# A change to a kernel

A Trainium2 kernel in Tile. Each change is traced through the code before it is run; then its result is given, and at the end why.

## The inputs

From the reference program:

~~~python
kernel_name = 'mk_xattn_ffn_d2_seqx_r8_df4a0a'
~~~

The reference program's inputs, by name, type and shape:

~~~text
x: float32 [64, 64, 128]
ctx_768: float32 [64, 64, 96]
mask_BxS_bf1: bool [64, 64]
mask_BxS2_bf1: bool [64, 64]
L0_xattn_Wq: float32 [128, 128]
L0_xattn_Wk: float32 [96, 128]
L0_xattn_Wv: float32 [96, 128]
L0_xattn_W_film_in: float32 [128, 256]
L0_xattn_b_film_in: float32 [256]
L0_xattn_W_film_out: float32 [128, 256]
L0_xattn_b_film_out: float32 [256]
L0_xattn_g_norm_in: float32 [128]
L0_xattn_b_norm_in: float32 [128]
L0_xattn_g_norm_out: float32 [128]
L0_xattn_b_norm_out: float32 [128]
L0_xattn_g_ffn: float32 [128]
L0_xattn_b_ffn: float32 [128]
L0_xattn_W1: float32 [128, 512]
L0_xattn_b1: float32 [512]
L0_xattn_W2: float32 [512, 128]
L0_xattn_b2: float32 [128]
L0_xattn_log_dt: float32 [128]
L0_xattn_A_re: float32 [128, 64]
L0_xattn_A_im: float32 [128, 64]
L0_xattn_C_re: float32 [128, 64]
L0_xattn_C_im: float32 [128, 64]
L0_xattn_D_skip: float32 [128]
L0_xattn_mod_gate: float32 []
L0_ffn_rw1: float32 [128, 512]
L0_ffn_rb1: float32 [512]
L0_ffn_rw2: float32 [512, 8]
L0_ffn_rb2: float32 [8]
L0_ffn_ew1: float32 [8, 128, 512]
L0_ffn_eb1: float32 [8, 512]
L0_ffn_ew2: float32 [8, 512, 128]
L0_ffn_eb2: float32 [8, 128]
L1_xattn_Wq: float32 [128, 128]
L1_xattn_bq: float32 [128]
L1_xattn_Wk: float32 [96, 128]
L1_xattn_bk: float32 [128]
L1_xattn_Wv: float32 [96, 128]
L1_xattn_bv: float32 [128]
L1_xattn_Wo: float32 [128, 128]
L1_xattn_bo: float32 [128]
L1_xattn_scale: float32 [1]
L1_ffn_Wg: float32 [8, 128]
L1_ffn_W1: float32 [8, 256, 128]
L1_ffn_b1: float32 [8, 256]
L1_ffn_A1: float32 [8, 16, 128]
L1_ffn_B1: float32 [8, 256, 16]
L1_ffn_W2: float32 [8, 128, 256]
L1_ffn_b2: float32 [8, 128]
L1_ffn_A2: float32 [8, 16, 256]
L1_ffn_B2: float32 [8, 128, 16]
L1_ffn_W3: float32 [8, 256, 128]
L1_ffn_b3: float32 [8, 256]
L1_ffn_A3: float32 [8, 16, 128]
L1_ffn_B3: float32 [8, 256, 16]
~~~

## The kernel

This version passes the check below. Parts that the changes do not touch are left out, as marked.

~~~python
import math
from contextlib import ExitStack
import numpy as np
import concourse.bass as bass
import concourse.tile as tile
from concourse import mybir
from concourse._compat import with_exitstack
# ... lines 8 to 13 stand in the diff
ALU = mybir.AluOpType
AX = mybir.AxisListType
PSUM = bass.MemoryType.PSUM
DRAM = bass.MemoryType.DRAM
P = 128
NT = 32
NG = 8
GT = 4
EPS = 1e-5
TAKEN = -3.0e38
MASKED = -1.0e30
# ... lines 25 to 30 stand in the diff
    ("log_dt", 1), ("D_skip", 1), ("g_ffn", 1), ("b_ffn", 1), ("b1", 4), ("rb1", 4),
    ("bq", 1), ("bk", 1), ("bv", 1), ("eb1", 32), ("lb1", 16), ("lb3", 16),
    ("A_re", 64), ("A_im", 64), ("C_re", 64), ("C_im", 64),
):
    PV[_n] = (_at, _w)
    _at += _w
NPV = _at
RV = {}
# ... lines 39 to 45 stand in the diff
NRV = _at
def bc(ap, axis, n):
    a = ap.unsqueeze(axis)
    shape = list(a.shape)
    shape[axis] = n
    return a.to_broadcast(shape)
def pipelined(stages, beside=()):
    todo, live, beside = list(stages), [], list(beside)
    end = object()
    while todo or live:
        if todo:
            live.append(todo.pop(0))
        live = [s for s in live if next(s, end) is not end]
        beside = [s for s in beside if next(s, end) is not end]
    for s in beside:
        for _ in s:
            pass
@with_exitstack
def fused_kernel(ctx: ExitStack, tc: tile.TileContext, d, out):
    nc = tc.nc
    V, A, G, T = nc.vector, nc.scalar, nc.gpsimd, nc.tensor
    cst = ctx.enter_context(tc.tile_pool(name="cst", bufs=1))
    wk = ctx.enter_context(tc.tile_pool(name="wk", bufs=2))
    sm = ctx.enter_context(tc.tile_pool(name="sm", bufs=3))
    pst = ctx.enter_context(tc.tile_pool(name="pst", bufs=2, space=PSUM))
    psm = ctx.enter_context(tc.tile_pool(name="psm", bufs=4, space=PSUM))
    pss = ctx.enter_context(tc.tile_pool(name="pss", bufs=2, space=PSUM))
    dram = ctx.enter_context(tc.tile_pool(name="dram", bufs=1, space=DRAM))
    def pt():
        return pst.tile([P, 512], F32, tag="t", name="pt")
    def pm():
        return psm.tile([P, 512], F32, tag="m", name="pm")
    def ps():
        return pss.tile([P, 512], F32, tag="s", name="ps")
    def w4(tag, **kw):
        return wk.tile([P, GT, P], F32, tag=tag, name=tag, **kw)
    x_v = d["x"].rearrange("(n p) c -> p n c", p=P)
    ctx_v = d["ctx"].rearrange("(n p) c -> p n c", p=P)
    out_v = out.rearrange("(n p) c -> p n c", p=P)
    X = []
    for g in range(NG):
        X.append(cst.tile([P, GT, P], F32, tag=f"X{g}", name=f"X{g}"))
    ctxT = [cst.tile([96, 512], F32, tag=f"ctxT{g}", name=f"ctxT{g}") for g in range(NG)]
    nc.sync.dma_start(X[0], x_v[:, 0:GT, :])
    pv = cst.tile([P, NPV], F32, name="pv")
    nc.sync.dma_start(pv, d["pv"])
    rv = cst.tile([P, NRV], F32, name="rv")
    nc.scalar.dma_start(rv, d["rv"].to_broadcast([P, NRV]))
    def col(name, i=0):
        a, _ = PV[name]
        return pv[:, a + i : a + i + 1]
    def cols(name):
        a, w = PV[name]
        return pv[:, a : a + w]
    def row(name):
        a, w = RV[name]
        return rv[:, a : a + w]
    def load(name, shape, src, eng=nc.sync):
        t = cst.tile(shape, F32, tag=name, name=name)
        eng.dma_start(t, src)
        return t
    Wq0 = load("Wq0", [P, P], d["Wq0"])
    Wk0 = load("Wk0", [96, P], d["Wk0"])
    Wv0 = load("Wv0", [96, P], d["Wv0"])
    WF = load("WF", [P, 512], d["WF"])
    vm8 = cst.tile([P, NT, 64], U8, name="vm8")
    for b2 in range(2):
        nc.scalar.dma_start(
            vm8[64 * b2 : 64 * b2 + 64],
            bc(d["vmask"].rearrange("(n two) g -> two n g", two=2)[b2], 0, 64),
        )
    tm8 = cst.tile([P, NT], U8, name="tm8")
    nc.scalar.dma_start(tm8, d["tmask"])
    W1 = load("W1", [P, 512], d["W1"])
    W2 = load("W2", [P, 4, P], d["W2"].rearrange("(c p) e -> p c e", p=P))
    rw1 = load("rw1", [P, 512], d["rw1"])
    rw2 = load("rw2", [P, 4, E8], d["rw2"].rearrange("p (c e) -> p c e", e=E8))
    Wq1 = load("Wq1", [P, P], d["Wq1"])
    Wk1 = load("Wk1", [96, P], d["Wk1"])
# ... lines 125 to 131 stand in the diff
    G.memset(ones, 1.0)
    mhalf = cst.tile([P, GT], F32, name="mhalf")
    G.memset(mhalf, -0.5)
    tri = cst.tile([P, P], F32, name="tri")
    G.affine_select(
        out=tri, in_=ones, compare_op=ALU.is_gt, fill=0.0, base=0, pattern=[[1, P]], channel_multiplier=-1
    )
    I2 = cst.tile([P, 64], F32, name="I2")
    V.tensor_tensor(I2, ident[:, 0:64], ident[:, 64:128], ALU.add)
    def block_mask(name, width, n):
        m = cst.tile([P, n], F32, tag=name, name=name)
        G.affine_select(
            out=m, in_=ones[:, 0:n], compare_op=ALU.is_ge, fill=0.0, base=0,
            pattern=[[-width, n]], channel_multiplier=1,
        )
        G.affine_select(
            out=m, in_=m, compare_op=ALU.is_ge, fill=0.0, base=width - 1,
            pattern=[[width, n]], channel_multiplier=-1,
        )
        return m
    m32 = block_mask("m32", 32, 4)
    m64 = block_mask("m64", 64, 2)
    m8 = block_mask("m8", 8, 16)
    mh = cst.tile([P, 4], F32, name="mh")
# ... lines 156 to 161 stand in the diff
    mg = row("mod_gate")
    V.tensor_scalar(WF, WF, mg, None, ALU.mult)
    fb = cst.tile([P, 512], F32, name="fb")
    V.tensor_scalar(fb[:, 0:256], row("bf_in"), mg, None, ALU.mult)
# ... lines 166 to 178 stand in the diff
            V.bn_stats(st[:, j, :], src[:, j, :])
        mv = keep if keep is not None else sm.tile([P, GT, 2], F32, tag="mv", name="mv")
        for j in range(GT):
            V.bn_aggr(mv[:, j, :], st[:, j, :])
        ve = sm.tile([P, GT], F32, tag="ve", name="ve")
        G.tensor_scalar(ve, mv[:, :, 1], EPS, None, ALU.add)
        G.tensor_tensor(mv[:, :, 1], ve, mhalf, ALU.pow)
        return mv
    def ln_apply(dst, src, mv):
        for j in range(GT):
            V.tensor_scalar(dst[:, j, :], src[:, j, :], mv[:, j, 0:1], mv[:, j, 1:2], ALU.subtract, ALU.mult)
# ... lines 190 to 196 stand in the diff
    stat = [big.tile([P, GT, 2], F32, tag=f"stat{g}", name=f"stat{g}") for g in range(NG)]
    cT = [big.tile([P, 512], F32, tag=f"cT{g}", name=f"cT{g}") for g in range(NG)]
    XC = [big.tile([P, P, 16], F32, tag=f"XC{h}", name=f"XC{h}") for h in range(2)]
    BT = big.tile([P, P, 64], F32, name="BT")
    def s4d_kernel():
        bt, x1 = BT.rearrange("p d l -> p (d l)"), XC[1].rearrange("p d n -> p (d n)")
        place = {}
        def s(tag, n=64, parts=P):
            at = place.setdefault(tag, sum(-(-w // 64) * 64 for w in width.values()))
            width[tag] = n
            assert at + n <= 2048
            return x1[0:parts, at : at + n]
        width = {}
        def tt(o, a, b, op, eng=G):
            eng.tensor_tensor(o, a, b, op)
            return o
        Are, Aim, Cre, Cim = (cols(n) for n in ("A_re", "A_im", "C_re", "C_im"))
        ebase = s("ebase")
        G.memset(ebase, math.e)
        fix = 1.0 - math.log(float(np.float32(math.e)))
        def exp_to(o, x, n):
            t = s("exc", n)
            G.tensor_tensor(o, ebase[:, 0:n], x, ALU.pow)
            G.tensor_scalar(t, x, fix, 1.0, ALU.mult, ALU.add)
            G.tensor_tensor(o, o, t, ALU.mult)
        dt = s("dt", 1)
        exp_to(dt, col("log_dt"), 1)
# ... lines 224 to 228 left out
        yield
        V.reciprocal(q, q)
        V.tensor_scalar(q, q, 2.0, None, ALU.mult)
        are, th = s("are"), s("th")
        V.tensor_scalar(are, Are, dt, None, ALU.mult)
        V.tensor_scalar(th, Aim, dt, None, ALU.mult)
        er = s("er")
        exp_to(er, are, 64)
# ... lines 237 to 246 left out
        A.activation(sn, th, AF.Sin)
        A.activation(sh, th, AF.Sin, scale=0.5)
        yield
        cs = s("cs")
        tt(cs, sh, sh, ALU.mult)
        G.tensor_scalar(cs, cs, -2.0, 1.0, ALU.mult, ALU.add)
# ... lines 253 to 313 left out
        G.affine_select(
            out=flip, in_=flip, compare_op=ALU.not_equal, fill=1.0, base=-63,
            pattern=[[1, 127]], channel_multiplier=1,
# ... lines 317 to 329 left out
    wa = l0.enter_context(tc.tile_pool(name="wa", bufs=2))
    SC0 = 1.0 / float(np.sqrt(32).astype(np.float32))
    def attn0(g, pp, sh):
        if pp == 0:
# ... lines 334 to 337 left out
            mv = ln_stats(X[g], stat[g])
# ... lines 339 to 345 left out
            xT = wk.tile([P, 512], F32, tag="xT", name="xT")
# ... lines 347 to 375 left out
        mx = wa.tile([P, 8, 4, 8], F32, tag="mx", name="mx")
# ... lines 377 to 398 left out
        for b2 in range(2):
            A.activation(am2[:, :, b2, :], am, AF.Copy, scale=m64[:, b2 : b2 + 1])
        if pp == 0:
            mv = ln_stats(sh["xt"])
# ... lines 403 to 410 left out
        if pp == 0:
            sh["amT"] = wa.tile([P, 512], F32, tag="amT", name="amT")
        amT = sh["amT"]
        A.copy(amT[:, 256 * pp : 256 * pp + 256], t[:, 0:256])
        if pp == 0:
            return
        v = pm()
        for j in range(GT):
            T.matmul(v[:, j * P : (j + 1) * P], ctxT[g][:, j * P : (j + 1) * P], Wv0, start=True, stop=True)
        Vg = wa.tile([P, GT, P], F32, tag="Vg", name="Vg")
        A.copy(Vg.rearrange("p j c -> p (j c)"), v)
        c = pm()
        for j in range(GT):
            T.matmul(c[:, j * P : (j + 1) * P], Vg[:, j, :], amT[:, j * P : (j + 1) * P], start=True, stop=True)
        A.copy(cT[g], c)
        yield
# ... lines 427 to 436 left out
    def film(g, pp, which):
        f_ps = pm()
        for jj in range(2):
            j = 2 * pp + jj
            T.matmul(
# ... lines 442 to 444 left out
        f = wa.tile([P, 2, 256], F32, tag="f", name="f")
        V.tensor_tensor(
            f, f_ps.rearrange("p (j c) -> p j c", j=2), bc(fb[:, 256 * which : 256 * which + 256], 1, 2), ALU.add
        )
        return f
    def conv(h):
        for d0 in range(0, P, 32):
            for b2 in range(2):
                r = slice(64 * b2, 64 * b2 + 64)
                y = pm()
                for dd in range(32):
                    T.matmul(
                        y[r, dd * 16 : (dd + 1) * 16], BT[r, d0 + dd, :], XC[h][r, d0 + dd, :],
                        start=True, stop=True,
                    )
                A.copy(XC[h][r, d0 : d0 + 32, :].rearrange("p d n -> p (d n)"), y[r, :])
            yield
    def post0(g):
        xt = w4("xt")
        ln_apply(xt, X[g], stat[g])
        xs = w4("xl")
        n0 = (GT * g) % 16
        for pp in range(2):
            f = film(g, pp, 1)
            yv = XC[g // 4][:, :, n0 + 2 * pp : n0 + 2 * pp + 2].rearrange("p d n -> p n d")
            xp = xs[:, 2 * pp : 2 * pp + 2, :]
# ... lines 471 to 481 stand in the diff
        V.tensor_scalar(hT, t, col("g_ffn"), col("b_ffn"), ALU.mult, ALU.add)
        gl = wa.tile([P, 4, 512], F32, tag="big", name="gl")
        for c in range(4):
            h_ps = pm()
            T.matmul(h_ps, W1[:, c * P : (c + 1) * P], hT, start=True, stop=True)
            A.activation(gl[:, c, :], h_ps, AF.Gelu, bias=col("b1", c))
        yield
        o = pm()
        for j in range(GT):
            for c in range(4):
                T.matmul(
                    o[:, j * P : (j + 1) * P], gl[:, c, j * P : (j + 1) * P], W2[:, c, :],
                    start=(c == 0), stop=(c == 3),
                )
# ... lines 496 to 502 stand in the diff
        G.tensor_tensor(X[g], X[g], on, ALU.add)
    def convolutions():
        yield from s4d_kernel()
        shared[4]["free"] = True
        for h in range(2):
            while "done" not in shared[4 * h + 3]:
                yield
            yield from conv(h)
    shared = [{} for _ in range(NG)]
    pipelined(
        [attn0(g, pp, shared[g]) for g in range(NG) for pp in range(2)]
        + [iter(()), iter(())] + [post0(g) for g in range(4)],
        [convolutions()],
    )
# ... lines 517 to 548 stand in the diff
        hr = we.tile([P, 4, 512], F32, tag="h", name="hr")
        for c in range(4):
            h_ps = pm()
            T.matmul(h_ps, rw1[:, c * P : (c + 1) * P], xT, start=True, stop=True)
            A.activation(hr[:, c, :], h_ps, AF.Relu, bias=col("rb1", c))
        yield
        l_ps = ps()
        for j in range(GT):
            for c in range(4):
                T.matmul(
                    l_ps[:, j * E8 : (j + 1) * E8], hr[:, c, j * P : (j + 1) * P], rw2[:, c, :],
                    start=(c == 0), stop=(c == 3),
                )
        lg = sm.tile([P, GT, E8], F32, tag="lg", name="lg")
        V.tensor_tensor(
            lg, l_ps[:, 0 : GT * E8].rearrange("p (j e) -> p j e", e=E8), bc(row("rb2"), 1, GT), ALU.add
# ... lines 565 to 571 stand in the diff
            V.tensor_tensor(cum[:, n0 + j + 1, :], cum[:, n0 + j, :], sel[:, j, :], ALU.add)
        p_ps = ps()
        T.matmul(p_ps[:, 0 : GT * E8], tri, sel.rearrange("p j e -> p (j e)"), start=True, stop=False)
        T.matmul(
            p_ps[:, 0 : GT * E8], ones, cum[:, n0:n1, :].rearrange("p j e -> p (j e)"), start=False, stop=True
        )
        po = sm.tile([P, 2, GT, E8], F32, tag="po", name="po")
        V.tensor_tensor(
            po, oh, bc(p_ps[:, 0 : GT * E8].rearrange("p (j e) -> p j e", e=E8), 1, 2), ALU.mult
# ... lines 581 to 597 stand in the diff
        for j in range(GT):
            V.max(mx[:, j, :], lg[:, j, :])
            V.max_index(ix[:, j, :], mx[:, j, :], lg[:, j, :])
        ef = sm.tile([P, 2, GT], F32, tag="ef", name="ef")
        V.tensor_copy(ef, ix[:, :, 0:2].rearrange("p j k -> p k j"))
        oh = sm.tile([P, 2, GT, E8], F32, tag="oh", name="oh")
# ... lines 604 to 621 stand in the diff
        yield
        h = we.tile([P, 4, 512], F32, tag="h", name="h")
        for c in range(4):
            h_ps = pm()
            T.matmul(h_ps, ew1[:, e, c * P : (c + 1) * P], dT, start=True, stop=True)
            if c % 2:
                V.tensor_scalar(h[:, c, :], h_ps, col("eb1", 4 * e + c), 0.0, ALU.add, ALU.max)
            else:
                A.activation(h[:, c, :], h_ps, AF.Relu, bias=col("eb1", 4 * e + c))
        yield
        o = pm()
        for j in range(4):
            for c in range(4):
                T.matmul(
                    o[:, j * P : (j + 1) * P], h[:, c, j * P : (j + 1) * P], ew2[:, e, c, :],
                    start=(c == 0), stop=(c == 3),
# ... lines 638 to 646 stand in the diff
        V.tensor_scalar(w[:, 0, :], w[:, 1, :], 1.0, None, ALU.add)
# ... lines 648 to 705 stand in the diff
            V.tensor_tensor(wv, u, wv, ALU.add)
    vmk = w1.tile([P, 8, 2, 8], F32, name="vmk")
    for a in range(2):
        V.tensor_copy(vmk[:, :, a, :], m64[:, a : a + 1].unsqueeze(2).to_broadcast([P, 8, 8]))
    smk = w1.tile([P, 4, 2, 2], F32, name="smk")
    for a in range(2):
        V.tensor_copy(smk[:, :, a, :], m64[:, a : a + 1].unsqueeze(2).to_broadcast([P, 4, 2]))
    Vz = [w1.tile([P, 8, 16, 9], F32, tag=f"Vz{i}", name=f"Vz{i}") for i in range(2)]
    for i in range(2):
        V.tensor_copy(
            Vz[i][:, :, :, 8], bc(vmk[:, :, :, 0].rearrange("p a b -> p (a b)"), 1, 8)
# ... lines 717 to 722 stand in the diff
            G.tensor_tensor(X[g], X[g], bc(row("bo"), 1, GT), ALU.add)
            k = pm()
            T.matmul(k, Wk1, ctxT[g], start=True, stop=True)
            kb = wf.tile([P, 512], F32, tag="kb", name="kb")
            A.activation(kb, k, AF.Identity, bias=col("bk"))
            t = to_features(xn)
            xT = wk.tile([P, 512], F32, tag="xT", name="xT")
            A.copy(xT, t)
            q = pm()
            T.matmul(q, Wq1, xT, start=True, stop=True)
            qb = wf.tile([P, 512], F32, tag="qb", name="qb")
            A.activation(qb, q, AF.Identity, bias=col("bq"))
            sh["Qz"] = Qz = wf.tile([P, 8, 4, 64], F32, tag="Qz", name="Qz")
            sh["Kz"] = Kz = wf.tile([P, 8, 4, 64], F32, tag="Kz", name="Kz")
            kv, qv = kb.rearrange("p (b k) -> p b k", k=64), qb.rearrange("p (b q) -> p b q", q=64)
            for i in range(4):
                A.activation(Kz[:, :, i, :], kv, AF.Copy, scale=mh[:, i : i + 1])
            for i in range(4):
                V.tensor_scalar(Qz[:, :, i, :], qv, rms[:, i : i + 1], None, ALU.mult)
        yield
        vz = Vz[g % 2]
        if j % 2 == 0:
            v = pm()
            for b in range(4):
                for i in range(2):
                    T.matmul(
# ... lines 749 to 757 left out
        for b in (2 * j, 2 * j + 1):
            s_ps = pm()
            for rr in range(2):
                T.matmul(
# ... lines 762 to 765 left out
            mxs = sm.tile([P, 8], F32, tag="mxs", name="mxs")
            V.tensor_reduce(mxs, sv, AX.X, ALU.max)
            e = wf.tile([P, 8, 64], F32, tag="e1", name="e1", bufs=4)
            V.tensor_tensor(e, sv, bc(mxs, 2, 64), ALU.subtract)
            A.activation(e, e, AF.Exp)
            es.append(e.rearrange("p h k -> p (h k)"))
        yield
        av = pss.tile([P, 2, 144], F32, tag="s", name="av")
        for bb in range(2):
            t = pt()
            for i in range(4):
                T.transpose(t[:, i * P : (i + 1) * P], es[bb][:, i * P : (i + 1) * P], ident)
            eT = wf.tile([P, 512], F32, tag="eT", name="eT")
            A.copy(eT, t)
            vb = vz[:, 2 * j + bb].rearrange("p (rr r2 hp h2) c -> p rr hp r2 (h2 c)", rr=2, r2=2, hp=2)
            for i in range(4):
                T.matmul(
# ... lines 783 to 785 left out
        yield
        a9 = av.rearrange("p b (h c) -> p (b h) c", c=9)
        rc = sm.tile([P, 2, 16], F32, tag="rc", name="rc")
        V.reciprocal(rc.rearrange("p b h -> p (b h)"), a9[:, :, 8])
        V.tensor_tensor(rc, rc, bc(smk.rearrange("p a b c -> p (a b c)"), 1, 2), ALU.mult)
        on = wf.tile([P, 2, P], F32, tag="on", name="on")
        V.tensor_tensor(
            on.rearrange("p b (h c) -> p (b h) c", c=8), a9[:, :, 0:8],
            bc(rc.rearrange("p b h -> p (b h)"), 2, 8), ALU.mult,
        )
        yield
        o_ps = ps()
        for bb in range(2):
            T.matmul(o_ps[:, 64 * bb : 64 * bb + 64], on[:, bb, :], I2, start=True, stop=True)
        if j == 0:
            sh["oT"] = wf.tile([P, 512], F32, tag="oT", name="oT")
        oT = sh["oT"]
        A.activation(oT[:, j * P : (j + 1) * P], o_ps[:, 0:P], AF.Identity, bias=col("bv"))
        if j < GT - 1:
            return
        yield
        o = pm()
# ... lines 808 to 822 stand in the diff
        l_ps = ps()
        for j in range(GT):
# ... lines 825 to 875 stand in the diff
        "g_ffn": f(a0 + "g_ffn")[:, None], "b_ffn": f(a0 + "b_ffn")[:, None],
        "b1": chunks(f(a0 + "b1")), "rb1": chunks(f(f0 + "rb1")),
        "bq": f(a1 + "bq")[:, None], "bk": f(a1 + "bk")[:, None], "bv": f(a1 + "bv")[order][:, None],
        "eb1": chunks(f(f0 + "eb1").ravel()), "lb1": chunks(f(f1 + "b1").ravel()),
        "lb3": chunks(f(f1 + "b3").ravel()),
        "A_re": f(a0 + "A_re"), "A_im": f(a0 + "A_im"), "C_re": f(a0 + "C_re"), "C_im": f(a0 + "C_im"),
# ... lines 882 to 888 stand in the diff
    d = {
        "x": f("x").reshape(-1, P),
        "ctx": f("ctx_768").reshape(-1, 96),
        "tmask": f("mask_BxS_bf1").reshape(NT, P).T.view(np.uint8),
        "vmask": f("mask_BxS2_bf1").view(np.uint8),
        "pv": np.concatenate([vec[n] for n in PV], axis=1),
        "rv": np.concatenate([rows[n] for n in RV])[None, :],
        "Wq0": f(a0 + "Wq"), "Wk0": f(a0 + "Wk"), "Wv0": f(a0 + "Wv"),
        "WF": np.concatenate([f(a0 + "W_film_in"), f(a0 + "W_film_out")], axis=1),
# ... lines 898 to 915 stand in the diff
    import concourse.bacc as bacc
    from concourse.bass_utils import run_bass_kernel_spmd
    arrays = {f"in_{k}": v for k, v in _layout(inputs).items()}
    nc = bacc.Bacc("TRN2", target_bir_lowering=False, num_devices=1)
    d = {
        k[3:]: nc.dram_tensor(k, v.shape, mybir.dt.from_np(v.dtype), kind="ExternalInput").ap()
        for k, v in arrays.items()
    }
    out = nc.dram_tensor("out_0", (NT * P, P), F32, kind="ExternalOutput").ap()
    with tile.TileContext(nc) as tc:
        fused_kernel(tc, d, out)
    r = run_bass_kernel_spmd(nc, [arrays], core_ids=[0])
    return r.results[0]["out_0"].reshape(_SHAPE)
~~~

## The check

Each version is built for the chip and then run in the instruction-level simulator with its race detector on. The run must end, and the outputs must be finite and agree with the reference within bounds. A version can fail by a data race, a semaphore race, a deadlock, NaN or inf, wrong values, a read of memory that it has not written, or a refusal by the build. The simulator fills memory that was never written with NaN and refuses most reads of bytes that still belong to an earlier tile. Tile gives a tile its slot at its first write; tiles of one tag take their slots in the order in which the code first writes them, while other ready work may be reordered; a deadlock over slots is found when the kernel is built. The race detector takes semaphore waits and drains, with what follows from them, as order. Queue order serves between TensorE's matmuls and transposes, except in the row-tile case below; on another engine it does not order a compute instruction's write after an earlier compute instruction's read, whatever the distance. It also counts as data races, when nothing orders them, two engines on one PSUM bank and 32-partition quadrant, reads included; two matmuls from different row tiles of one tiling mode into one bank and quadrant; and two Pool instructions in which different Q7 cores both read or both write the same 16 partitions, the cores being counted from each operand's start partition. A wait on an engine's compute instruction covers its earlier compute instructions. Most reads of SBUF or PSUM bytes last written under another tensor's name are refused, padding included.

## Change 1, to the kernel above

~~~diff
--- before.py
+++ after.py
@@ -8,6 +8,7 @@
 from concourse.masks import make_identity
 F32 = mybir.dt.float32
 I32 = mybir.dt.int32
+BF16 = mybir.dt.bfloat16
 U32 = mybir.dt.uint32
 U8 = mybir.dt.uint8
 AF = mybir.ActivationFunctionType
@@ -25,6 +26,13 @@
 E8 = 8
 CAP = 512
 NSLOT = E8 * CAP
+NTOK = NT * P
+RW = 132
+DEST, WT, FLAG = P, P + 1, P + 2
+NOWHERE = 1 << 20
+REG = NTOK + P
+NT1 = 2 * NT + E8 - 1
+TB = 72
 PV = {}
 _at = 0
 for _n, _w in (
@@ -39,7 +47,7 @@
 _at = 0
 for _n, _w in (
     ("g_in", 128), ("b_in", 128), ("g_out", 128), ("b_out", 128), ("b2", 128), ("bo", 128),
-    ("eb2", 1024), ("bf_in", 256), ("bf_out", 256), ("rb2", 8), ("mod_gate", 1), ("scale", 1),
+    ("bf_in", 256), ("bf_out", 256), ("rb2", 8), ("mod_gate", 1), ("scale", 1),
 ):
     RV[_n] = (_at, _w)
     _at += _w
@@ -125,7 +133,6 @@
     Wv1 = load("Wv1", [96, P], d["Wv1"])
     Wo1 = load("Wo1", [P, P], d["Wo1"])
     WgT = load("WgT", [P, E8], d["WgT"])
-    lb2 = load("lb2", [E8, P], d["lb2"])
     ident = cst.tile([P, P], F32, name="ident")
     make_identity(nc, ident)
     ones = cst.tile([P, P], F32, name="ones")
@@ -156,6 +163,13 @@
     V.tensor_reduce(mh, m8.rearrange("p (r h) -> p h r", h=4), AX.X, ALU.add)
     iota8 = cst.tile([P, E8], F32, name="iota8")
     G.iota(iota8, pattern=[[1, E8]], base=0, channel_multiplier=0, allow_small_or_imprecise_dtypes=True)
+    tok = cst.tile([P, 2, NT], I32, name="tok")
+    G.iota(tok, pattern=[[NTOK, 2], [P, NT]], base=0, channel_multiplier=1)
+    empty = cst.tile([P, RW], F32, name="empty")
+    G.memset(empty, 0.0)
+    nowhere = cst.tile([P, 1], I32, name="nowhere")
+    G.memset(nowhere, NOWHERE)
+    V.tensor_copy(empty[:, DEST : DEST + 1].bitcast(I32), nowhere)
     tm4 = cst.tile([P, NT], F32, name="tm4")
     V.tensor_copy(tm4, tm8)
     V.tensor_scalar(tm4, tm4, 0.25, None, ALU.mult)
@@ -166,13 +180,19 @@
     V.tensor_scalar(fb[:, 256:512], row("bf_out"), mg, None, ALU.mult)
     V.tensor_scalar(fb[:, 0:128], fb[:, 0:128], 1.0, None, ALU.add)
     V.tensor_scalar(fb[:, 256:384], fb[:, 256:384], 1.0, None, ALU.add)
-    disp = dram.tile([NSLOT, P], F32, name="disp")
-    eo_d = dram.tile([NSLOT, P], F32, name="eo_d")
+    disp = dram.tile([NSLOT, RW], F32, name="disp")
+    nc.sync.dma_start(disp.rearrange("(p a) c -> p a c", p=P), bc(empty, 1, NSLOT // P))
+    Y0 = dram.tile([2 * NTOK, P], F32, name="Y0")
     zero = cst.tile([P, 512], F32, name="zero")
     G.memset(zero, 0.0)
     nc.sync.dma_start(
-        disp.rearrange("(p a b) c -> p a (b c)", p=P, b=4), bc(zero, 1, NSLOT // P // 4)
+        Y0.rearrange("(p a b) c -> p a (b c)", p=P, b=4), bc(zero, 1, 2 * NTOK // P // 4)
     )
+    D1 = dram.tile([E8 * REG + P, RW], F32, name="D1")
+    nc.scalar.dma_start(D1[E8 * REG : E8 * REG + P, :], empty)
+    Y1 = dram.tile([2 * NTOK, P], F32, name="Y1")
+    Y0_v = Y0.rearrange("(k n p) c -> p k n c", k=2, p=P)
+    Y1_v = Y1.rearrange("(k n p) c -> p k n c", k=2, p=P)
     def ln_stats(src, keep=None):
         st = sm.tile([P, GT, 6], F32, tag="st", name="st")
         for j in range(GT):
@@ -190,7 +210,7 @@
     def to_features(src):
         t = pt()
         for j in range(GT):
-            T.transpose(t[:, j * P : (j + 1) * P], src[:, j, :], ident)
+            T.transpose(t[:, j * P : (j + 1) * P], src[:, j, 0:P], ident)
         return t
     l0 = ExitStack()
     big = l0.enter_context(tc.tile_pool(name="big", bufs=1))
@@ -471,11 +491,11 @@
             V.tensor_tensor(xp, yv, f[:, :, 0:128], ALU.mult)
             V.tensor_tensor(xp, xp, f[:, :, 128:256], ALU.add)
         G.tensor_tensor(xs, xt, xs, ALU.add)
-        xtb = w4("xtb", bufs=3)
+        xtb = wa.tile([P, GT, P], F32, tag="xtb", name="xtb", bufs=3)
         G.tensor_tensor(xtb, xs, bc(row("b2"), 1, GT), ALU.add)
         mv = ln_stats(xs)
         yield
-        hn = w4("hn")
+        hn = wa.tile([P, GT, P], F32, tag="hn", name="hn")
         ln_apply(hn, xs, mv)
         t = to_features(hn)
         hT = wk.tile([P, 512], F32, tag="xT", name="hT")
@@ -496,7 +516,7 @@
         yield
         V.tensor_tensor(xtb, o.rearrange("p (j c) -> p j c", j=GT), xtb, ALU.add)
         mv = ln_stats(xtb)
-        on = w4("hn")
+        on = wa.tile([P, GT, P], F32, tag="hn", name="on")
         ln_apply(on, xtb, mv)
         G.tensor_tensor(on, on, bc(row("g_out"), 1, GT), ALU.mult)
         G.tensor_tensor(on, on, bc(row("b_out"), 1, GT), ALU.add)
@@ -517,32 +537,34 @@
     pipelined([post0(g) for g in range(4, NG)])
     l0.close()
     lw = ctx.enter_context(tc.tile_pool(name="lw", bufs=1))
-    W1e = lw.tile([P, E8, 256], F32, name="W1e")
-    W3e = lw.tile([P, E8, 256], F32, name="W3e")
+    WE = lw.tile([P, E8, 516], F32, name="WE")
+    W1e, W3e = WE[:, :, 0:256], WE[:, :, 256:512]
     W2e = lw.tile([P, E8, 2, P], F32, name="W2e")
     nc.sync.dma_start(W1e, d["lW1"].rearrange("p (e h) -> p e h", e=E8))
     nc.sync.dma_start(W3e, d["lW3"].rearrange("p (e h) -> p e h", e=E8))
+    V.tensor_copy(WE[:, :, 512:514], cols("lb1").rearrange("p (e c) -> p e c", c=2))
+    V.tensor_copy(WE[:, :, 514:516], cols("lb3").rearrange("p (e c) -> p e c", c=2))
     nc.sync.dma_start(W2e, d["lW2"].rearrange("p (e c h) -> p e c h", e=E8, c=2))
     l1 = ExitStack()
     ew = l1.enter_context(tc.tile_pool(name="ew", bufs=1))
     we = l1.enter_context(tc.tile_pool(name="we", bufs=2))
     ew1 = ew.tile([P, E8, 512], F32, name="ew1")
+    eb2 = ew.tile([P, E8 * P], F32, name="eb2")
+    nc.scalar.dma_start(eb2, d["eb2"].to_broadcast([P, E8 * P]))
     ew2 = ew.tile([P, E8, 4, P], F32, name="ew2")
     for e in range(E8):
         nc.sync.dma_start(ew1[:, e, :], d["ew1"][e])
         nc.sync.dma_start(ew2[:, e, :, :], d["ew2"][e].rearrange("(c p) k -> p c k", p=P))
-    ldif = ew.tile([P, NT], F32, name="ldif")
-    kept = ew.tile([P, 2, NT], F32, name="kept")
-    gidx = ew.tile([P, 2, NT], I32, name="gidx")
     sidx = ew.tile([P, 2, NT], I32, name="sidx")
     cum = ew.tile([P, NT + 1, E8], F32, name="cum")
     V.memset(cum[:, 0, :], 0.0)
     def route(g):
         n0, n1 = GT * g, GT * g + GT
         mv = ln_stats(X[g])
-        xn = we.tile([P, GT, P], F32, tag="xn", name="xn", bufs=5)
-        ln_apply(xn, X[g], mv)
-        t = to_features(xn)
+        xr = [we.tile([P, GT, RW], F32, tag=f"xr{k}", name=f"xr{k}", bufs=4) for k in range(2)]
+        ln_apply(xr[0][:, :, 0:P], X[g], mv)
+        G.tensor_copy(xr[1][:, :, 0:P], xr[0][:, :, 0:P])
+        t = to_features(xr[0])
         xT = wk.tile([P, 512], F32, tag="xT", name="xT")
         A.copy(xT, t)
         yield
@@ -565,7 +587,10 @@
         )
         yield
         mx, oh, ef = top2(lg)
-        V.tensor_tensor(ldif[:, n0:n1], mx[:, :, 1], mx[:, :, 0], ALU.subtract)
+        for k in range(2):
+            V.tensor_tensor(xr[k][:, :, WT], mx[:, :, 1], mx[:, :, 0], ALU.subtract)
+            V.memset(xr[k][:, :, FLAG : FLAG + 1], 1.0 - k)
+            V.tensor_copy(xr[k][:, :, DEST].bitcast(I32), tok[:, k, n0:n1])
         sel = sm.tile([P, GT, E8], F32, tag="sel", name="sel")
         V.tensor_tensor(sel, oh[:, 0], oh[:, 1], ALU.add)
         for j in range(GT):
@@ -581,17 +606,14 @@
         )
         pos = sm.tile([P, 2, GT], F32, tag="pos", name="pos")
         V.tensor_reduce(pos, po, AX.X, ALU.add)
-        V.tensor_scalar(kept[:, :, n0:n1], pos, float(CAP), None, ALU.is_lt)
         pc = sm.tile([P, 2, GT], F32, tag="pc", name="pc")
-        V.tensor_scalar(pc, pos, CAP - 1.0, None, ALU.min)
-        V.scalar_tensor_tensor(pc, ef, float(CAP), pc, ALU.mult, ALU.add)
-        V.tensor_copy(gidx[:, :, n0:n1], pc)
+        V.scalar_tensor_tensor(pc, ef, float(CAP), pos, ALU.mult, ALU.add)
         V.tensor_scalar(pos, pos, float(CAP), 65536.0, ALU.is_ge, ALU.mult)
         V.tensor_tensor(pos, pos, pc, ALU.add)
         V.tensor_copy(sidx[:, :, n0:n1], pos)
         for j in range(GT):
             for k in range(2):
-                scatter(xn[:, j, :], sidx[:, k, n0 + j : n0 + j + 1])
+                scatter(disp, xr[k][:, j, :], sidx[:, k, n0 + j : n0 + j + 1], NSLOT)
     def top2(lg):
         mx = sm.tile([P, GT, 8], F32, tag="mx8", name="mx8")
         ix = sm.tile([P, GT, 8], U32, tag="ix8", name="ix8")
@@ -604,18 +626,26 @@
         for k in range(2):
             V.tensor_tensor(oh[:, k], bc(iota8, 1, GT), bc(ef[:, k, :], 2, E8), ALU.is_equal)
         return mx, oh, ef
-    scattered = []
-    def scatter(rows, idx):
+    scattered = {}
+    def scatter(dst, rows, idx, n):
         q = G.indirect_dma_start(
-            out=disp[:, :], out_offset=bass.IndirectOffsetOnAxis(ap=idx, axis=0),
-            in_=rows, in_offset=None, bounds_check=NSLOT - 1, oob_is_err=False,
-        )
-        for o in scattered:
-            tc.declare_no_dep(q.ins, o.ins, reason="every slot is written by one token at most")
-        scattered.append(q)
+            out=dst[:, :], out_offset=bass.IndirectOffsetOnAxis(ap=idx, axis=0),
+            in_=rows, in_offset=None, bounds_check=n - 1, oob_is_err=False,
+        )
+        alone(dst, q)
+    def alone(dst, q):
+        for o in scattered.setdefault(dst.name, []):
+            tc.declare_no_dep(q.ins, o.ins, reason="the writes are to different rows")
+        scattered[dst.name].append(q)
     def expert(e):
-        dx = we.tile([P, 4, P], F32, tag="dx", name="dx")
+        dx = we.tile([P, 4, RW], F32, tag="dx", name="dx", bufs=4)
         nc.sync.dma_start(dx, disp[e * CAP : (e + 1) * CAP, :].rearrange("(s p) c -> p s c", p=P))
+        w = sm.tile([P, 2, 4], F32, tag="ew", name="ew")
+        A.activation(w[:, 0, :], dx[:, :, WT], AF.Exp)
+        V.tensor_scalar(w[:, 1, :], w[:, 0, :], 1.0, None, ALU.add)
+        V.reciprocal(w[:, 1, :], w[:, 1, :])
+        V.tensor_tensor(w[:, 0, :], w[:, 0, :], dx[:, :, FLAG], ALU.max)
+        V.tensor_tensor(w[:, 0, :], w[:, 0, :], w[:, 1, :], ALU.mult)
         t = to_features(dx)
         dT = wk.tile([P, 512], F32, tag="xT", name="dT")
         V.tensor_copy(dT, t)
@@ -638,9 +668,11 @@
                 )
         eo = we.tile([P, 4, P], F32, tag="eo", name="eo")
         V.tensor_tensor(
-            eo, o.rearrange("p (j c) -> p j c", j=4), bc(row("eb2")[:, e * P : (e + 1) * P], 1, 4), ALU.add
-        )
-        nc.sync.dma_start(eo_d[e * CAP : (e + 1) * CAP, :].rearrange("(s p) c -> p s c", p=P), eo)
+            eo, o.rearrange("p (j c) -> p j c", j=4), bc(eb2[:, e * P : (e + 1) * P], 1, 4), ALU.add
+        )
+        V.tensor_tensor(eo, eo, bc(w[:, 0, :], 2, P), ALU.mult)
+        for j in range(4):
+            scatter(Y0, eo[:, j, :], dx[:, j, DEST : DEST + 1].bitcast(I32), 2 * NTOK)
     def pair_weights(dif, n, pool):
         w = pool.tile([P, 2, n], F32, tag="pw", name="pw")
         A.activation(w[:, 1, :], dif, AF.Exp)
@@ -648,58 +680,41 @@
         V.reciprocal(w[:, 0, :], w[:, 0, :])
         V.tensor_tensor(w[:, 1, :], w[:, 1, :], w[:, 0, :], ALU.mult)
         return w
-    def combine(g, w):
-        for j in range(GT):
-            n = GT * g + j
-            for k in range(2):
-                ga = we.tile([P, P], F32, tag="ga", name="ga", bufs=8)
-                G.indirect_dma_start(
-                    out=ga, out_offset=None, in_=eo_d[:, :],
-                    in_offset=bass.IndirectOffsetOnAxis(ap=gidx[:, k, n : n + 1], axis=0),
-                    bounds_check=NSLOT - 1, oob_is_err=False,
-                )
-                V.scalar_tensor_tensor(X[g][:, j, :], ga, w[:, k, n : n + 1], X[g][:, j, :], ALU.mult, ALU.add)
     pipelined([route(g) for g in range(NG)])
     pipelined([expert(e) for e in range(E8)])
-    w = pair_weights(ldif, NT, ew)
-    V.tensor_tensor(w, w, kept, ALU.mult)
-    for g in range(NG):
-        combine(g, w)
     l1.close()
     rms = lw.tile([P, 4], F32, name="rms")
     V.tensor_scalar(rms, m32, row("scale"), None, ALU.mult)
     l2 = ExitStack()
+    wg = ctx.enter_context(tc.tile_pool(name="wg", bufs=2))
     wf = l2.enter_context(tc.tile_pool(name="wf", bufs=2))
     w1 = l2.enter_context(tc.tile_pool(name="wf1", bufs=1))
-    low = w1.tile([P, E8 * 384], F32, name="low")
-    lo = {}
-    for i, n in enumerate("132"):
-        at = 0
-        for m in "AB":
-            src = d["l" + m + n]
-            part = low[32 * i : 32 * i + 16, at : at + src.shape[1]]
-            nc.sync.dma_start(part, src)
-            lo[m + n] = part.rearrange("r (e k) -> r e k", e=E8)
-            at += src.shape[1]
     def merge():
         for e in range(0, E8, 2):
+            low = w1.tile([80, 2, 384], F32, tag="low", name="low", bufs=2)
+            lo = {}
+            for i, n in enumerate("132"):
+                part = low[32 * i : 32 * i + 16]
+                nc.sync.dma_start(part, d["lAB" + n].rearrange("r (e k) -> r e k", e=E8)[:, e : e + 2, :])
+                wa_ = 256 if n == "2" else 128
+                lo["A" + n], lo["B" + n] = part[:, :, 0:wa_], part[:, :, wa_:384]
             for W, a_, b_ in ((W1e, "A1", "B1"), (W3e, "A3", "B3")):
                 yield
                 u = pm()
                 for i in range(2):
                     T.matmul(
-                        u[:, 256 * i : 256 * i + 256], lo[a_][:, e + i, :], lo[b_][:, e + i, :],
+                        u[:, 256 * i : 256 * i + 256], lo[a_][:, i, :], lo[b_][:, i, :],
                         start=True, stop=True,
                     )
-                wv = W[:, e : e + 2, :].rearrange("p e h -> p (e h)")
-                V.tensor_tensor(wv, u, wv, ALU.add)
+                wv = W[:, e : e + 2, :]
+                V.tensor_tensor(wv, u.rearrange("p (e h) -> p e h", e=2), wv, ALU.add)
             yield
             u = pm()
             for i in range(2):
                 for c in range(2):
                     at = (2 * i + c) * P
                     T.matmul(
-                        u[:, at : at + P], lo["A2"][:, e + i, c * P : (c + 1) * P], lo["B2"][:, e + i, :],
+                        u[:, at : at + P], lo["A2"][:, i, c * P : (c + 1) * P], lo["B2"][:, i, :],
                         start=True, stop=True,
                     )
             wv = W2e[:, e : e + 2].rearrange("p e c h -> p (e c h)")
@@ -717,6 +732,10 @@
         )
     def attn1(g, j, sh):
         if j == 0:
+            for k in range(2):
+                y0 = wf.tile([P, GT, P], F32, tag="y0", name="y0")
+                nc.sync.dma_start(y0, Y0_v[:, k, GT * g : GT * g + GT, :])
+                G.tensor_tensor(X[g], X[g], y0, ALU.add)
             mv = ln_stats(X[g])
             xn = w4("xt")
             ln_apply(xn, X[g], mv)
@@ -808,15 +827,16 @@
         for i in range(GT):
             T.matmul(o[:, i * P : (i + 1) * P], oT[:, i * P : (i + 1) * P], Wo1, start=True, stop=True)
         V.tensor_tensor(X[g], o.rearrange("p (j c) -> p j c", j=GT), X[g], ALU.add)
-    shared = [{} for _ in range(NG)]
-    pipelined([attn1(g, j, shared[g]) for g in range(NG) for j in range(GT)], [merge()])
-    l2.close()
-    wg = ctx.enter_context(tc.tile_pool(name="wg", bufs=2))
-    def ffn1(g):
+    cum1 = lw.tile([P, NT + 1, E8], F32, name="cum1")
+    V.memset(cum1[:, 0, :], 0.0)
+    sidx1 = lw.tile([P, 2, NT], I32, name="sidx1")
+    def gate1(g):
+        n0, n1 = GT * g, GT * g + GT
         mv = ln_stats(X[g])
-        xn = w4("xt")
-        ln_apply(xn, X[g], mv)
-        t = to_features(xn)
+        xr = [wg.tile([P, GT, RW], F32, tag=f"xr{k}", name=f"xr{k}") for k in range(2)]
+        ln_apply(xr[0][:, :, 0:P], X[g], mv)
+        G.tensor_copy(xr[1][:, :, 0:P], xr[0][:, :, 0:P])
+        t = to_features(xr[0])
         xT = wk.tile([P, 512], F32, tag="xT", name="xT")
         A.copy(xT, t)
         yield
@@ -825,51 +845,146 @@
             T.matmul(l_ps[:, j * E8 : (j + 1) * E8], xT[:, j * P : (j + 1) * P], WgT, start=True, stop=True)
         lg = sm.tile([P, GT, E8], F32, tag="lg", name="lg")
         V.tensor_copy(lg, l_ps[:, 0 : GT * E8].rearrange("p (j e) -> p j e", e=E8))
-        mx, oh, _ = top2(lg)
+        mx, oh, ef = top2(lg)
         dif = sm.tile([P, GT], F32, tag="dif", name="dif")
         V.tensor_tensor(dif, mx[:, :, 1], mx[:, :, 0], ALU.subtract)
         w = pair_weights(dif, GT, sm)
-        V.tensor_tensor(oh, oh, bc(w, 3, E8), ALU.mult)
-        gate = sm.tile([P, GT, E8], F32, tag="gate", name="gate")
-        V.tensor_tensor(gate, oh[:, 0], oh[:, 1], ALU.add)
-        t = ps()
-        for j in range(GT):
-            T.transpose(t[0:E8, j * P : (j + 1) * P], gate[:, j, :], ident)
-        gT = wg.tile([E8, 512], F32, tag="gT", name="gT")
-        V.tensor_copy(gT, t[0:E8, :])
-        yield
-        b_ps = pm()
-        for j in range(GT):
-            T.matmul(b_ps[:, j * P : (j + 1) * P], gT[:, j * P : (j + 1) * P], lb2, start=True, stop=True)
-        V.tensor_tensor(X[g], b_ps.rearrange("p (j c) -> p j c", j=GT), X[g], ALU.add)
+        for k in range(2):
+            V.tensor_copy(xr[k][:, :, WT], w[:, k, :])
+            V.tensor_copy(xr[k][:, :, DEST].bitcast(I32), tok[:, k, n0:n1])
+            V.memset(xr[k][:, :, FLAG:RW], 0.0)
+        sel = sm.tile([P, GT, E8], F32, tag="sel", name="sel")
+        V.tensor_tensor(sel, oh[:, 0], oh[:, 1], ALU.add)
+        for j in range(GT):
+            V.tensor_tensor(cum1[:, n0 + j + 1, :], cum1[:, n0 + j, :], sel[:, j, :], ALU.add)
+        p_ps = ps()
+        T.matmul(p_ps[:, 0 : GT * E8], tri, sel.rearrange("p j e -> p (j e)"), start=True, stop=False)
+        T.matmul(
+            p_ps[:, 0 : GT * E8], ones, cum1[:, n0:n1, :].rearrange("p j e -> p (j e)"), start=False, stop=True
+        )
+        po = sm.tile([P, 2, GT, E8], F32, tag="po", name="po")
+        V.tensor_tensor(
+            po, oh, bc(p_ps[:, 0 : GT * E8].rearrange("p (j e) -> p j e", e=E8), 1, 2), ALU.mult
+        )
+        pos = sm.tile([P, 2, GT], F32, tag="pos", name="pos")
+        V.tensor_reduce(pos, po, AX.X, ALU.add)
+        V.scalar_tensor_tensor(sidx1[:, :, n0:n1], ef, float(REG), pos, ALU.mult, ALU.add)
+        for k in range(2):
+            for j in range(GT):
+                scatter(D1, xr[k][:, j, :], sidx1[:, k, n0 + j : n0 + j + 1], E8 * REG)
+    lb2 = lw.tile([1, E8 * P], F32, name="lb2")
+    nc.sync.dma_start(lb2, d["lb2"])
+    b2s = lw.tile([96, E8 * P], BF16, name="b2s")
+    G.memset(b2s, 0.0)
+    ones96 = lw.tile([96, P], BF16, name="ones96")
+    G.memset(ones96, 1.0)
+    for i in range(3):
+        part = b2s[32 * i : 32 * i + 1, :]
+        V.tensor_copy(part, lb2)
+        if i < 2:
+            V.tensor_tensor(lb2, lb2, part, ALU.subtract)
+    b2v = b2s.rearrange("p (e c) -> p e c", e=E8)
+    it8 = lw.tile([1, TB, E8], F32, name="it8")
+    G.iota(it8, pattern=[[1, TB], [0, E8]], base=0, channel_multiplier=0, allow_small_or_imprecise_dtypes=True)
+    itp = lw.tile([1, TB], F32, name="itp")
+    G.iota(itp, pattern=[[P, TB]], base=0, channel_multiplier=0, allow_small_or_imprecise_dtypes=True)
+    ire = lw.tile([1, E8], F32, name="ire")
+    G.iota(ire, pattern=[[REG, E8]], base=0, channel_multiplier=0, allow_small_or_imprecise_dtypes=True)
+    le8 = lw.tile([1, E8, E8], F32, name="le8")
+    G.affine_select(
+        out=le8, in_=bc(ones[0:1, 0:E8], 1, E8), compare_op=ALU.is_ge, fill=0.0, base=0,
+        pattern=[[1, E8], [-1, E8]], channel_multiplier=0,
+    )
+    te = lw.tile([1, TB], I32, name="te")
+    tr = lw.tile([1, TB], I32, name="tr")
+    def tables():
+        n_ps = ps()
+        T.matmul(n_ps[:, 0:E8], ones, cum1[:, NT, :], start=True, stop=True)
+        cnt = n_ps[0:1, 0:E8]
+        pr = lw.tile([1, E8], I32, name="pr")
+        V.tensor_tensor(pr, cnt, ire, ALU.add)
         for e in range(E8):
-            gg = wg.tile([P, 2, 512], F32, tag="gg", name="gg")
-            for c in range(2):
-                h1 = pm()
-                T.matmul(h1, W1e[:, e, c * P : (c + 1) * P], xT, start=True, stop=True)
-                h3 = pm()
-                T.matmul(h3, W3e[:, e, c * P : (c + 1) * P], xT, start=True, stop=True)
-                s1 = wg.tile([P, 512], F32, tag="s1", name="s1", bufs=3)
-                A.activation(s1, h1, AF.Silu, bias=col("lb1", 2 * e + c))
-                V.scalar_tensor_tensor(gg[:, c, :], h3, col("lb3", 2 * e + c), s1, ALU.add, ALU.mult)
-            y = pss.tile([P, 512], F32, tag="s", name="y")
-            for j in range(GT):
-                for c in range(2):
-                    T.matmul(
-                        y[:, j * P : (j + 1) * P], gg[:, c, j * P : (j + 1) * P], W2e[:, e, c, :],
-                        start=(c == 0), stop=(c == 1),
-                    )
-            yg = wg.tile([P, GT, P], F32, tag="yg", name="yg", bufs=3)
-            V.tensor_tensor(yg, y.rearrange("p (j c) -> p j c", j=GT), bc(gate[:, :, e], 2, P), ALU.mult)
-            G.tensor_tensor(X[g], X[g], yg, ALU.add)
+            r = nc.sync.value_load(pr[0:1, e : e + 1], min_val=e * REG, max_val=e * REG + NTOK)
+            alone(D1, nc.sync.dma_start(D1[bass.ds(r, P), :], empty))
+        tl = lw.tile([1, E8], F32, name="tl")
+        V.tensor_scalar(tl, cnt, 1.0 / P, 127.0 / 256.0, ALU.mult, ALU.add)
+        V.tensor_scalar(tl, tl, 12582912.0, None, ALU.add)
+        V.tensor_scalar(tl, tl, -12582912.0, None, ALU.add)
+        ts = lw.tile([1, E8, E8], F32, name="ts")
+        V.tensor_tensor(ts, le8, bc(tl, 1, E8), ALU.mult)
+        ce = lw.tile([1, E8], F32, name="ce")
+        V.tensor_reduce(ce, ts, AX.X, ALU.add)
+        past = lw.tile([1, TB, E8], F32, name="past")
+        V.tensor_tensor(past, it8, bc(ce, 1, TB), ALU.is_ge)
+        tf = lw.tile([1, TB], F32, name="tf")
+        V.tensor_reduce(tf, past, AX.X, ALU.add)
+        V.tensor_scalar(te, tf, E8 - 1.0, None, ALU.min)
+        V.tensor_scalar(tl, tl, -float(P), float(REG), ALU.mult, ALU.add)
+        V.tensor_tensor(past, past, bc(tl, 1, TB), ALU.mult)
+        V.tensor_reduce(tf, past, AX.X, ALU.add)
+        V.tensor_tensor(tf, tf, itp, ALU.add)
+        V.tensor_scalar(tr, tf, float(E8 * REG), None, ALU.min)
+    def ffn1(t):
+        at = nc.sync.value_load(tr[0:1, t : t + 1], min_val=0, max_val=E8 * REG)
+        dx = wh.tile([P, RW], F32, tag="dx1", name="dx1", bufs=6)
+        nc.sync.dma_start(dx, D1[bass.ds(at, P), :])
+        ev = V.value_load(te[0:1, t : t + 1], min_val=0, max_val=E8 - 1)
+        w = wh.tile([P, 516], F32, tag="w1", name="w1", bufs=4)
+        V.tensor_copy(w, WE[:, bass.ds(ev, 1), :].rearrange("p e h -> p (e h)"))
+        yield
+        x_ps = pt()
+        T.transpose(x_ps[:, 0:P], dx[:, 0:P], ident)
+        xT = wh.tile([P, P], F32, tag="xT1", name="xT1", bufs=3)
+        A.copy(xT, x_ps[:, 0:P])
+        yield
+        h = pm()
+        for c in range(4):
+            T.matmul(h[:, c * P : (c + 1) * P], w[:, c * P : (c + 1) * P], xT, start=True, stop=True)
+        s1 = wh.tile([P, 2, P], F32, tag="s1", name="s1", bufs=3)
+        gg = wh.tile([P, 2, P], F32, tag="gg", name="gg", bufs=3)
+        for c in range(2):
+            A.activation(s1[:, c, :], h[:, c * P : (c + 1) * P], AF.Silu, bias=w[:, 512 + c : 513 + c])
+            V.scalar_tensor_tensor(
+                gg[:, c, :], h[:, 256 + c * P : 384 + c * P], w[:, 514 + c : 515 + c], s1[:, c, :], ALU.add, ALU.mult
+            )
+        yield
+        ep = T.value_load(te[0:1, t : t + 1], min_val=0, max_val=E8 - 1)
+        y = ps()
+        T.matmul(y[:, 0:P], ones96, b2v[:, bass.ds(ep, 1), :], start=True, stop=False)
+        for c in range(2):
+            T.matmul(y[:, 0:P], gg[:, c, :], W2e[:, bass.ds(ep, 1), c, :], start=False, stop=(c == 1))
+        yo = wh.tile([P, P], F32, tag="yo", name="yo", bufs=4)
+        A.activation(yo, y[:, 0:P], AF.Copy, scale=dx[:, WT : WT + 1])
+        scatter(Y1, yo, dx[:, DEST : DEST + 1].bitcast(I32), 2 * NTOK)
+    def finish(g):
+        for k in range(2):
+            y1 = wh.tile([P, GT, P], F32, tag="y1", name="y1", bufs=4)
+            (nc.sync, nc.scalar)[k].dma_start(y1, Y1_v[:, k, GT * g : GT * g + GT, :])
+            V.tensor_tensor(X[g], X[g], y1, ALU.add)
         nc.sync.dma_start(out_v[:, GT * g : GT * g + GT, :], X[g])
-    pipelined([ffn1(g) for g in range(NG)])
+    shared = [{} for _ in range(NG)]
+    work = []
+    for g in range(NG):
+        work += [attn1(g, j, shared[g]) for j in range(GT)]
+        if g > 0:
+            work.append(gate1(g - 1))
+    work += [iter(()), iter(()), iter(()), gate1(NG - 1)]
+    pipelined(work, [merge()])
+    l2.close()
+    wh = ctx.enter_context(tc.tile_pool(name="wh", bufs=2))
+    tables()
+    pipelined([ffn1(t) for t in range(NT1)])
+    for g in range(NG):
+        finish(g)
 _SHAPE = (64, 64, 128)
 def _layout(i):
     f = lambda n: np.asarray(i[n])
     a0, f0, a1, f1 = "L0_xattn_", "L0_ffn_", "L1_xattn_", "L1_ffn_"
     def chunks(v):
         return v.reshape(-1, P).T
+    def low(a, b):
+        ab = [f(f1 + a).transpose(1, 0, 2), f(f1 + b).transpose(2, 0, 1)]
+        return np.concatenate(ab, axis=2).reshape(16, -1)
     order = np.arange(P).reshape(2, 2, 2, 2, 8).transpose(0, 2, 1, 3, 4).ravel()
     vec = {
         "log_dt": f(a0 + "log_dt")[:, None], "D_skip": f(a0 + "D_skip")[:, None],
@@ -882,7 +997,7 @@
     }
     rows = {
         "g_in": f(a0 + "g_norm_in"), "b_in": f(a0 + "b_norm_in"), "g_out": f(a0 + "g_norm_out"),
-        "b_out": f(a0 + "b_norm_out"), "b2": f(a0 + "b2"), "bo": f(a1 + "bo"), "eb2": f(f0 + "eb2").ravel(),
+        "b_out": f(a0 + "b_norm_out"), "b2": f(a0 + "b2"), "bo": f(a1 + "bo"),
         "bf_in": f(a0 + "b_film_in"), "bf_out": f(a0 + "b_film_out"), "rb2": f(f0 + "rb2"),
         "mod_gate": f(a0 + "mod_gate").reshape(1), "scale": f(a1 + "scale").reshape(1),
     }
@@ -898,18 +1013,13 @@
         "W1": f(a0 + "W1"), "W2": f(a0 + "W2"),
         "rw1": f(f0 + "rw1"),
         "rw2": f(f0 + "rw2").reshape(4, P, E8).transpose(1, 0, 2).reshape(P, -1),
-        "ew1": f(f0 + "ew1"), "ew2": f(f0 + "ew2"),
+        "ew1": f(f0 + "ew1"), "ew2": f(f0 + "ew2"), "eb2": f(f0 + "eb2").reshape(1, -1),
         "Wq1": f(a1 + "Wq"), "Wk1": f(a1 + "Wk"), "Wv1": f(a1 + "Wv"), "Wo1": f(a1 + "Wo")[order],
-        "WgT": f(f1 + "Wg").T, "lb2": f(f1 + "b2"),
+        "WgT": f(f1 + "Wg").T, "lb2": f(f1 + "b2").reshape(1, -1),
         "lW1": f(f1 + "W1").transpose(2, 0, 1).reshape(P, -1),
         "lW3": f(f1 + "W3").transpose(2, 0, 1).reshape(P, -1),
         "lW2": f(f1 + "W2").reshape(E8, P, 2, P).transpose(3, 0, 2, 1).reshape(P, -1),
-        "lA1": f(f1 + "A1").transpose(1, 0, 2).reshape(16, -1),
-        "lA2": f(f1 + "A2").transpose(1, 0, 2).reshape(16, -1),
-        "lA3": f(f1 + "A3").transpose(1, 0, 2).reshape(16, -1),
-        "lB1": f(f1 + "B1").transpose(2, 0, 1).reshape(16, -1),
-        "lB2": f(f1 + "B2").transpose(2, 0, 1).reshape(16, -1),
-        "lB3": f(f1 + "B3").transpose(2, 0, 1).reshape(16, -1),
+        "lAB1": low("A1", "B1"), "lAB2": low("A2", "B2"), "lAB3": low("A3", "B3"),
     }
     return {k: np.ascontiguousarray(v) for k, v in d.items()}
 def kernel(**inputs):
~~~

### Trace

1. The diff, hunk by hunk.
- Constants: `BF16`, `RW = 132`, `DEST, WT, FLAG` = 128, 129, 130, `REG` = 4224, `NT1` = 71, `TB` = 72. `eb2` leaves `rv`, and the `lb2` load moves.
- New `cst` tiles: `tok`, `empty`, `nowhere`.
- DRAM: `disp` becomes [4096, 132]. `Y0`, `D1` and `Y1` are new, and `eo_d` goes.
- `to_features` reads `src[:, j, 0:P]`. Tags `xtb` and `hn` move from `wk` to `wa`.
- `WE` [P, 8, 516] holds W1e, W3e and the biases. `eb2` is loaded into `ew`.
- `route`: tiles `xr0` and `xr1` [P, 4, 132], each scattered as whole rows.
- `expert`: forms the weight from `dx` and scatters into `Y0`. `combine` goes.
- `merge`: `low` is loaded per pair of experts. `attn1` adds `Y0`.
- New: `gate1`, `b2s`, `tables`, `ffn1(t)` with register offsets, and `finish`.
- `_layout` follows these changes.

2. The set-up tiles. `G.memset(empty, 0.0)` writes all 132 columns. `V.tensor_copy(empty[:, DEST : DEST + 1].bitcast(I32), nowhere)` then puts 2^20 into column 128, which is exact in fp32 and 4-byte aligned.
`tok[p, k, n]` = 4096k + 128n + p, at most 8191, inside the 8192 rows of `Y0`.
The fill of `disp` is 128 partitions by 32 rows, 4096 rows in all. The fill of `Y0` is 128 × 16 × 4 = 8192 rows. Both tensors are fully written before use.

3. Pools. `xtb` keeps `bufs=3`, and `hn` has two slots in `wa` as it had in `wk`, so the slot pattern of `post0` is unchanged. The definitions of most `wa` tiles are left out, so no SBUF total can be formed.
`wg` is entered on `ctx` before `wf` and `w1`, so `l2.close()` releases the two newest pools and `wh` opens after them.

4. Who writes each column of `xr[k]` in `route`? The tile is `we.tile([P, GT, RW], F32, tag=f"xr{k}", ..., bufs=4)`, columns 0 to 131.
- Columns 0 to 127: `ln_apply(xr[0][:, :, 0:P], X[g], mv)` and `G.tensor_copy(xr[1][:, :, 0:P], xr[0][:, :, 0:P])`.
- Column 129: `V.tensor_tensor(xr[k][:, :, WT], mx[:, :, 1], mx[:, :, 0], ALU.subtract)`.
- Column 130: `V.memset(xr[k][:, :, FLAG : FLAG + 1], 1.0 - k)`, which is the slice 130:131, one column.
- Column 128: `V.tensor_copy(xr[k][:, :, DEST].bitcast(I32), tok[:, k, n0:n1])`.
Column 131 is on none of these lines. The diff introduces `xr`, so every line that names it is printed, and no other write exists in `route`.

5. Who reads column 131? `to_features(xr[0])` reads `0:P` only. The scatter reads the whole row: `scatter(disp, xr[k][:, j, :], sidx[:, k, n0 + j : n0 + j + 1], NSLOT)` passes `in_=rows`, shape [128, 132], 528 bytes per partition.
First trip, g = 0, j = 0, k = 0: bytes 0 to 523 of the row are written, and bytes 524 to 527 are not.
At j = 3 the gap is bytes 2108 to 2111 of the 2112-byte tile.
For g = 0 to 3 each group takes a fresh slot of the four. For g = 4 to 7 a slot is reused, and the gap is still unwritten by any `xr` tile.

6. What do those bytes hold? `l0.close()` frees `big` and `wa` just before `lw`, `ew` and `we` open. `lw` holds `WE` at 16512 bytes and `W2e` at 8192 bytes, plus the smaller tiles. `ew` holds 16384 + 4096 + 16384 bytes, plus `sidx` and `cum`. That puts about 62 to 70 KiB ahead of `we`.
The freed region held `cT` at 16 KiB, `XC` at 16 KiB and `BT` at 32 KiB, then the tiles of `wa`. Among those, `gl` alone is 2 × 8 KiB and `xtb` is 3 × 2 KiB.
So the `xr` slots most likely lie on bytes last written under a layer-0 name such as `gl`, `xtb` or `Vg`. The check refuses most reads of bytes last written under another tensor's name, padding included.
If a slot lay on never-written memory, the read would still be one of memory that the kernel has not written. Either way the first scatter of `route(0)` performs an illegal read, on every schedule.

7. Does the index bound spare the read? Only rows with `pos >= CAP` get 65536 added and are dropped by `bounds_check=n - 1`. In tile n = 0, `cum[:, 0, :]` is 0 and `pos` is at most 127, so all 128 rows are moved.
The comparison with `gate1` is direct: there `V.memset(xr[k][:, :, FLAG:RW], 0.0)` covers 130:132 and the row is complete. The fault is confined to `route`.

8. `expert`. `dx` reads `disp` after the scatters, and the `declare_no_dep` edges on `disp` concern only pairs of scatters.
For k = 0 the weight is max(exp(d), 1)/(1 + exp(d)), with d ≤ 0, which is 1/(1 + exp(d)). For k = 1 it is exp(d)/(1 + exp(d)). Both match `pair_weights`.
Empty slots carry 2^20, above 8191, and are skipped. Dropped tokens keep the zero in `Y0`.
No compute instruction reads column 131 of `dx`, so the stray bytes would not reach the output.

9. `merge` and `attn1`. `part` starts at partitions 0, 32 and 64 of an 80-partition tile, and each matmul takes both operands from the same `part`. Each `u = pm()` is written from one row tile only. The widths are 128 + 256 and 256 + 128, both 384.
`y0` is written by DMA from the filled `Y0` before GpSimd reads it, and both operands are in SBUF.

10. `b2s`. At i = 1, `V.tensor_tensor(lb2, lb2, part, ALU.subtract)` has `lb2` at partition 0 and `part = b2s[32:33]` at partition 32.
The Trainium skill, "VectorE: DVE Perf Modes", states that the compiler back end refuses a `tensor_tensor` whose SBUF inputs start on different partitions (NCC_IBIR297). This kernel is built with `target_bir_lowering=False`, and the printed lines do not show whether that verifier runs. A refusal at build is possible and would come before any run.

11. `tables` and `ffn1`. `tl` is cnt/128 + 127/256 rounded to an integer: cnt 0 gives 0, cnt 1 gives 1, cnt 128 gives 1 and cnt 129 gives 2, which is the ceiling.
The 8192 rows over 8 experts need at most 64 + 7 = 71 tiles, equal to `NT1`. The padding write `D1[bass.ds(r, P), :]` ends at most at e·4224 + 4224. Spare tiles clamp to row 33792, which holds `empty`.
Every row of `Y1` is written once, since no token is dropped.
The 71 `value_load` calls of `ffn1` on each of three engines, and matmul operands at register offsets, are further build risks; the Trainium skill does not say whether they are accepted.

12. Weighing. The read of column 131 of `xr0` and `xr1` in `route` is certain on every schedule and is the first fault met once the simulator runs. The mixed-partition subtract, the register use and SBUF space could stop the build earlier, but none is established by the printed lines. The forecast is a refused read of unwritten or foreign bytes at the first scatter into `disp`, with a build refusal as the second most likely outcome.

Verdict before the run: it reads memory that it has not written, or goes out of bounds (chance of passing: 7 in 100).

### Result

The version read memory that it had not written, or went out of bounds.

~~~text
RuntimeError: Attempt to read data for sbuf tensor xr0_4076 (id: 444) accessed memory that's potentially conflicting with
  - gl_3948 (line 503, id: 425)
~~~

## Trying a fix

Steps 4 to 6 found this fault: the refused tensor `xr0_4076` is the `xr0` tile of `route`, whose column 131 no line writes, and `gl_3948` is the layer-0 tile that last wrote those bytes. A repair can write column 131 of both tiles before `scatter` reads whole rows.

~~~diff
--- before.py
+++ after.py
@@ -590,5 +590,5 @@
         for k in range(2):
             V.tensor_tensor(xr[k][:, :, WT], mx[:, :, 1], mx[:, :, 0], ALU.subtract)
-            V.memset(xr[k][:, :, FLAG : FLAG + 1], 1.0 - k)
+            V.memset(xr[k][:, :, FLAG:RW], 1.0 - k)
             V.tensor_copy(xr[k][:, :, DEST].bitcast(I32), tok[:, k, n0:n1])
         sel = sm.tile([P, GT, E8], F32, tag="sel", name="sel")
~~~

The memset now covers columns 130 and 131, so with columns 0 to 129 each scattered row is complete; only column 130 is read as the flag, and space does not change. `gate1` already fills `FLAG:RW`. What the first fault may hide is the later part: scatters into `Y0` and `D1`, register offsets in `ffn1`, and the bf16 bias matmul that shares an accumulation group with fp32 ones. The build has already passed, which favours a pass. Chance of passing: 72 in 100.

The patched version passed the check.

The run confirms that writing column 131 of `xr0` and `xr1` ends the refused read, and that nothing later in the version fails the check; the patched version was not run on a chip. The patch meets the check's rule by writing the bytes, and no check is loosened; since no instruction computes with column 131, the output stays the same and only the check is satisfied. It adds no instruction and gives up nothing of the change, as each `memset` only grows from one column to two. `gate1` needs no mending.

## Why change 1 failed

The deciding rule is the check's: most reads of bytes last written under another tensor's name are refused, padding included. The earlier kernel scattered `xn[:, j, :]`, whose 128 columns `ln_apply` wrote in full, so a whole-row scatter had no gap.

The message names no instruction. The reader is likely the first scatter of that tile, since the other reads of `xr[0]` stop at `0:P`.

The code settles that only the checker objects: without the repair, the stale word travels to `disp` and `dx`, where `expert` uses only `0:P`, `DEST`, `WT` and `FLAG` (not run on a chip).

The trace in hindsight. Steps 4 and 5 decided it, and both hold. Step 6 guessed the allocator's placement; the message confirms `gl`.

Step 6's "about 62 to 70 KiB ahead of `we`" is false: the named tiles sum to 62880 bytes (61.4 KiB), or 77008 bytes (75.2 KiB) with the later tiles of `lw`.

Step 3 could form no space total because of left-out `wa` tiles; the build found space. Step 10's subtract across partitions 0 and 32 stands in the patched version. This build accepted it, although the Trainium skill, "VectorE: DVE Perf Modes", has the compiler back end refuse it. Step 11's register offsets were accepted too.

To carry over. When a tile's rows are widened to carry extra fields and a DMA moves whole rows, list the writer of every column up to the row width, spare columns included, most of all where the pool opens on space that another pool has freed.
